# A change to a kernel

A Trainium2 kernel in Tile. Each change is traced through the code before it is run; then its result is given, and at the end why.

## The inputs

From the reference program:

~~~python
kernel_name = 'mk_seq_preln_d1_jaxref_r4_d8db09'
~~~

The reference program's inputs, by name, type and shape:

~~~text
L0_attn_x: float32 [8, 1024, 512]
L0_attn_W_to_kv: float32 [128, 512]
L0_attn_W_compress: float32 [64, 128]
L0_attn_ln_gamma: float32 [64]
L0_attn_ln_beta: float32 [64]
L0_attn_W_q_comp: float32 [64, 64]
L0_attn_W_kv_comp: float32 [128, 64]
L0_attn_W_comp2lat: float32 [128, 64]
L0_attn_W_out_res: float32 [512, 128]
L0_attn_b_out_res: float32 [512]
L0_ffn_W1: float32 [2048, 512]
L0_ffn_W2: float32 [512, 2048]
L0_ffn_W3: float32 [2048, 512]
~~~

## The kernel

This version passes the check below. Lines that stand in the diff are not repeated here, as marked.

~~~python
from contextlib import ExitStack
import numpy as np
import concourse.bass as bass
# ... lines 4 to 10 stand in the diff
AF = mybir.ActivationFunctionType
ALU = mybir.AluOpType
# ... lines 13 to 23 stand in the diff
    tc: tile.TileContext,
    x: bass.AP,
    wkv: bass.AP,
    wcT: bass.AP,
    wqkT: bass.AP,
    wv2: bass.AP,
    gam2: bass.AP,
    bet: bass.AP,
    wc2l: bass.AP,
    woutT: bass.AP,
    bout: bass.AP,
    w1t: bass.AP,
    w3t: bass.AP,
    w2t: bass.AP,
    cosd: bass.AP,
    sind: bass.AP,
    maskd: bass.AP,
    hadd: bass.AP,
    out: bass.AP,
):
# ... lines 44 to 310 stand in the diff
        OS = sp.tile([128, 512], F16, tag="QS", name=f"OS{g}", bufs=2)
# ... lines 312 to 427 stand in the diff
        0.133352146, 0.100000001, 0.0749894157, 0.0562341288, 0.0421696492, 0.0316227786,
        0.0237137359, 0.0177827943, 0.0133352149, 0.00999999978, 0.00749894232, 0.00562341325,
        0.00421696482, 0.00316227786, 0.00237137382, 0.00177827943, 0.00133352145, 0.00100000005,
        0.000749894185, 0.000562341302, 0.000421696488, 0.000316227786, 0.000237137385,
        0.00017782794, 0.00013335215], dtype=np.float32)
    fr = (inv[:, None] * np.arange(T, dtype=np.float32)[None, :]).astype(np.float32)
    fr = np.tile(fr.astype(np.float64), (4, 1))
    cos, sin = np.cos(fr).astype(np.float32), np.sin(fr).astype(np.float32)
    mask = np.where(np.arange(128)[None, :] > np.arange(128)[:, None],
                    np.float32(-1e37), np.float32(0)).astype(np.float32)
    h = np.ones((1, 1), np.float32)
    while h.shape[0] < 128:
        h = np.block([[h, h], [h, -h]])
    return cos, sin, mask, h.astype(np.float32)
def kernel(**inputs):
    import concourse.bacc as bacc
    from concourse.bass_utils import run_bass_kernel_spmd
    i = {k.replace("L0_", ""): np.asarray(v) for k, v in inputs.items()}
    wq, wkvc = i["attn_W_q_comp"], i["attn_W_kv_comp"]
    wk, wv = wkvc[0:64], wkvc[64:128]
    perm = np.r_[32:64, 0:32]
    plain = np.concatenate([wq, wk], 0).T
    rot = np.concatenate([wq[perm], wk[perm]], 0).T
    wqkT = np.stack([plain, rot], 1)
    gam = i["attn_ln_gamma"].reshape(64, 1)
    def blocks(w):
        return w.reshape(16, 128, 4, 128).transpose(0, 3, 2, 1).reshape(2048, 512)
    cos, sin, mask, had = _consts()
    arrs = {
        "x": i["attn_x"].reshape(8192, 512),
        "wkv": i["attn_W_to_kv"],
        "wcT": i["attn_W_compress"].T,
        "wqkT": np.concatenate([wqkT, wqkT], 0),
        "wv2": np.concatenate([wv, wv], 1),
        "gam2": np.concatenate([gam, gam], 0),
        "bet": i["attn_ln_beta"].reshape(64, 1),
        "wc2l": i["attn_W_comp2lat"],
        "woutT": i["attn_W_out_res"].T,
        "bout": i["attn_b_out_res"],
        "w1t": blocks(i["ffn_W1"]),
        "w3t": blocks(i["ffn_W3"]),
        "w2t": i["ffn_W2"].T,
        "cosd": cos,
        "sind": sin,
        "maskd": mask,
        "hadd": had,
    }
    arrs = {k: np.ascontiguousarray(v) for k, v in arrs.items()}
    nc = bacc.Bacc("TRN2", target_bir_lowering=False, num_devices=1, dynamic_dma_scratch_size=256)
    args = [nc.dram_tensor(k, v.shape, F32, kind="ExternalInput").ap() for k, v in arrs.items()]
    args.append(nc.dram_tensor("out", (8192, 512), F32, kind="ExternalOutput").ap())
    with tile.TileContext(nc) as tc:
        tile_latent_attn__then__fwht_ffn(tc, *args)
    r = run_bass_kernel_spmd(nc, [arrs], core_ids=[0])
    return r.results[0]["out"].reshape(8, 1024, 512)
~~~

## The check

Each version is built for the chip and then run in the instruction-level simulator with its race detector on. The run must end, and the outputs must be finite and agree with the reference within bounds. A version can fail by a data race, a semaphore race, a deadlock, NaN or inf, wrong values, a read of memory that it has not written, or a refusal by the build. The simulator fills memory that was never written with NaN and refuses most reads of bytes that still belong to an earlier tile. Tile gives a tile its slot at its first write; tiles of one tag take their slots in the order in which the code first writes them, while other ready work may be reordered; a deadlock over slots is found when the kernel is built. The race detector takes semaphore waits and drains, with what follows from them, as order. Queue order serves between TensorE's matmuls and transposes, except in the row-tile case below; on another engine it does not order a compute instruction's write after an earlier compute instruction's read, whatever the distance. It also counts as data races, when nothing orders them, two engines on one PSUM bank and 32-partition quadrant, reads included; two matmuls from different row tiles of one tiling mode into one bank and quadrant; and two Pool instructions in which different Q7 cores both read or both write the same 16 partitions, the cores being counted from each operand's start partition. A wait on an engine's compute instruction covers its earlier compute instructions. Most reads of SBUF or PSUM bytes last written under another tensor's name are refused, padding included.

## Change 1, to the kernel above

~~~diff
--- before.py
+++ after.py
@@ -4,7 +4,6 @@
 import concourse.tile as tile
 from concourse import bass_isa, mybir
 from concourse._compat import with_exitstack
-from concourse.masks import make_identity
 F16 = mybir.dt.float16
 F32 = mybir.dt.float32
 I32 = mybir.dt.int32
@@ -13,11 +12,17 @@
 AX = mybir.AxisListType
 T = 1024
 D = 512
-NG = 16
+NB = 8
+NCH = 2
+NP = 8
 EPS = 1e-5
-CW = 16.0
+CW = 64.0
 HK = 2.0 ** -22 / (CW * CW)
 NSC = 16.0
+PRODS = {
+    "P1": (0, 0), "P2": (1, 2), "P3": (6, 12), "P4": (2, 10),
+    "P5": (3, 4), "P6": (4, 6), "P7": (5, 8),
+}
 @with_exitstack
 def tile_latent_attn__then__fwht_ffn(
     ctx: ExitStack,
@@ -44,267 +49,310 @@
     nc = tc.nc
     V, S, G, PE = nc.vector, nc.scalar, nc.gpsimd, nc.tensor
     const = ctx.enter_context(tc.tile_pool(name="const", bufs=1))
-    wp = ctx.enter_context(tc.tile_pool(name="wp", bufs=1))
     sp = ctx.enter_context(tc.tile_pool(name="sp", bufs=1))
-    mm = ctx.enter_context(tc.tile_pool(name="mm", bufs=4, space=bass.MemoryType.PSUM))
-    at = ctx.enter_context(tc.tile_pool(name="at", bufs=4, space=bass.MemoryType.PSUM))
+    ps = ctx.enter_context(tc.tile_pool(name="ps", bufs=1, space=bass.MemoryType.PSUM))
+    dr = ctx.enter_context(tc.tile_pool(name="dr", bufs=1, space=bass.MemoryType.DRAM))
+    def bank(name, which="at", shape=(128, 512), dt=F32):
+        return ps.tile(list(shape), dt, tag=which, name=name, bufs={"mm": 5, "at": 3}[which])
     def ftile(name):
-        return sp.tile([128, 512], F32, tag="f", name=name, bufs=7)
+        return sp.tile([128, 512], F32, tag="f", name=name, bufs=6)
+    def gtile(name):
+        return sp.tile([128, 512], F32, tag="ft", name=name, bufs=9)
+    def tmp(shape, name, dt=F32):
+        return sp.tile(shape, dt, tag="hid", name=name, bufs=16)
     def stile(shape, name, dt=F32):
         return sp.tile(shape, dt, tag="s", name=name, bufs=24)
-    def load(shape, src, name, dt=F32, tmp=False):
-        t = sp.tile(shape, dt, tag="f", name=name, bufs=7) if tmp else const.tile(shape, dt, name=name)
+    def hilo(name):
+        return sp.tile([128, 2, 512], F16, tag="sp", name=name, bufs=4)
+    def load(shape, src, name, keep=False):
+        t = const.tile(shape, F32, name=name) if keep else tmp(shape, name)
         nc.sync.dma_start(t, src)
         return t
     xt = {}
-    def load_x(g):
-        for i in range(4):
-            r = g * 512 + i * 128
-            xt[g, i] = sp.tile([128, D], F32, tag="xy", name=f"x{g}_{i}", bufs=9)
-            nc.sync.dma_start(xt[g, i], x[r : r + 128, :])
-    load_x(0)
-    ident = const.tile([128, 128], F16, name="ident")
-    make_identity(nc, ident)
-    wkv_sb = load([128, D], wkv, "wkv_sb", tmp=True)
-    wcT_sb = load([128, 64], wcT, "wcT_sb", tmp=True)
-    wqkT_sb = load([128, 2, 128], wqkT, "wqkT_sb", tmp=True)
-    wv2_sb = load([64, 128], wv2, "wv2_sb", tmp=True)
+    def load_x(b, half):
+        for i in range(4 * half, 4 * half + 4):
+            r = b * T + i * 128
+            xt[b, i] = sp.tile([128, D], F32, tag="xy", name=f"x{b}_{i}", bufs=16)
+            nc.sync.dma_start(xt[b, i], x[r : r + 128, :])
+    load_x(0, 0)
+    wkv_sb = load([128, D], wkv, "wkv_sb")
+    wcT_sb = load([128, 64], wcT, "wcT_sb")
+    wqkT_sb = load([128, 2, 128], wqkT, "wqkT_sb")
+    wv2_sb = load([64, 128], wv2, "wv2_sb")
     gam_sb = load([128, 1], gam2, "gam_sb")
     bet_sb = load([64, 1], bet, "bet_sb")
-    wc2l_sb = load([128, 64], wc2l, "wc2l_sb", tmp=True)
-    cos_sb = load([128, T], cosd, "cos_sb")
-    sin_sb = load([128, T], sind, "sin_sb")
-    mask_sb = load([128, 128], maskd, "mask_sb")
-    had_sb = load([128, 128], hadd, "had_sb")
+    wc2l_sb = load([128, 64], wc2l, "wc2l_sb")
+    load_x(0, 1)
+    wo = load([128, D], woutT, "wo")
+    bo = load([128, D], bout.partition_broadcast(128), "bo")
+    cos_sb = load([128, T], cosd, "cos_sb", True)
+    sin_sb = load([128, T], sind, "sin_sb", True)
+    mask_sb = load([128, 128], maskd, "mask_sb", True)
+    had_sb = load([128, 128], hadd, "had_sb", True)
     nhalf = const.tile([128, 4], F32, name="nhalf")
     V.memset(nhalf, -0.5)
+    phalf = const.tile([128, 2], F32, name="phalf")
+    V.memset(phalf, 0.5)
     ones = const.tile([128, 1], F32, name="ones")
     V.memset(ones, 1.0)
-    def pow2_scale(mx, c, name, n=1):
+    def pow2_scale(mx, c, name, n=1, root=False):
         red = stile([128, n], f"{name}_red")
         G.partition_all_reduce(red, mx, 128, bass_isa.ReduceOp.max)
-        V.tensor_scalar(red, red, 2.0 ** -30, None, ALU.max)
+        V.tensor_scalar(red, red, 2.0 ** -60 if root else 2.0 ** -30, None, ALU.max)
+        if root:
+            G.tensor_tensor(red, red, phalf[:, 0:n], ALU.pow)
         e = stile([128, n], f"{name}_e")
         V.tensor_scalar(e.bitcast(I32), red.bitcast(I32), 0x7F800000, None, ALU.bitwise_and)
         s = stile([128, n], f"{name}_s")
         V.reciprocal(s, e)
-        if c != 1.0:
-            V.tensor_scalar(s, s, c, None, ALU.mult)
+        V.tensor_scalar(s, s, c, None, ALU.mult)
         return e, s
     def absmax(dst, src):
         V.tensor_reduce(dst, src, AX.X, ALU.max, apply_absolute_value=True)
-    psA = at.tile([128, 256], F32, tag="at", name="psA")
-    for k in range(4):
-        PE.matmul(psA[:, k * 64 : k * 64 + 64], wkv_sb[:, k * 128 : k * 128 + 128], wcT_sb,
-                  start=True, stop=True)
-    mA = stile([128, 1], "mA")
-    absmax(mA, psA)
-    _, sA = pow2_scale(mA, 2.0 ** 13, "sA")
-    aH = const.tile([128, 256], F16, name="aH")
-    aL = const.tile([128, 256], F16, name="aL")
-    S.activation(aH, psA, AF.Copy, scale=sA)
-    V.scalar_tensor_tensor(aL, psA, sA, aH, ALU.mult, ALU.subtract)
-    epc = const.tile([128, 1], F32, name="epc")
-    V.tensor_tensor(epc, sA, sA, ALU.mult)
-    V.tensor_scalar(epc, epc, EPS * 65536.0, None, ALU.mult)
-    wg = ftile("wg")
-    wgv = wg[:, 0:256].rearrange("p (a b) -> p a b", a=2)
-    V.tensor_scalar(wg[:, 0:256], wqkT_sb.rearrange("p a b -> p (a b)"), gam_sb, None, ALU.mult)
-    V.tensor_scalar(wgv[:, 1, 0:32], wgv[:, 1, 0:32], -1.0, None, ALU.mult)
-    V.tensor_scalar(wgv[:, 1, 64:96], wgv[:, 1, 64:96], -1.0, None, ALU.mult)
-    wab = ftile("wab")
-    V.tensor_scalar(wab[:, 0:128], wgv[:, 0, :], 0.0, None, ALU.max)
-    V.tensor_scalar(wab[:, 128:256], wgv[:, 0, :], 0.0, None, ALU.min)
-    V.tensor_tensor(wab[:, 0:128], wab[:, 0:128], wab[:, 128:256], ALU.subtract)
-    wrn = ftile("wrn")
-    wrv = wrn[:, 0:128]
-    V.tensor_copy(wrv, wqkT_sb[:, 1, :])
-    V.tensor_scalar(wrv[:, 0:32], wrv[:, 0:32], -1.0, None, ALU.mult)
-    V.tensor_scalar(wrv[:, 64:96], wrv[:, 64:96], -1.0, None, ALU.mult)
-    psB = at.tile([128, 4], F32, tag="at", name="psB")
-    PE.matmul(psB[:, 0:1], wqkT_sb[0:64, 0, :], bet_sb, start=True, stop=True)
-    PE.matmul(psB[:, 1:2], wrv[0:64, :], bet_sb, start=True, stop=True)
-    PE.matmul(psB[:, 2:3], wab[0:64, 0:128], ones[0:64], start=True, stop=True)
-    rb = stile([128, 4], "rb")
-    V.tensor_copy(rb[:, 0:3], psB[:, 0:3])
-    rbd = stile([128, 1], "rbd")
-    absmax(rbd, rb[:, 0:1])
-    V.scalar_tensor_tensor(rbd, rb[:, 2:3], 8.0, rbd, ALU.mult, ALU.add)
-    _, sQ = pow2_scale(rbd, 2.0 ** 13, "sQ")
-    qbias = const.tile([128, 2], F32, name="qbias")
-    V.tensor_scalar(qbias, rb[:, 0:2], sQ, None, ALU.mult)
-    kap = const.tile([128, 1], F32, name="kap")
-    V.reciprocal(kap, sQ)
-    V.tensor_tensor(kap, kap, kap, ALU.mult)
-    V.tensor_scalar(kap, kap, 0.125, None, ALU.mult)
-    wqs = ftile("wqs")
-    V.tensor_scalar(wqs[:, 0:256], wg[:, 0:256], sQ, 1.0 / NSC, ALU.mult, ALU.mult)
-    qwH = const.tile([128, 2, 128], F16, name="qwH")
-    qwL = const.tile([128, 2, 128], F16, name="qwL")
-    V.tensor_copy(qwH.rearrange("p a b -> p (a b)"), wqs[:, 0:256])
-    V.tensor_tensor(qwL.rearrange("p a b -> p (a b)"), wqs[:, 0:256],
-                    qwH.rearrange("p a b -> p (a b)"), ALU.subtract)
-    wo = ftile("wo")
-    nc.sync.dma_start(wo, woutT)
-    V.tensor_tensor(wo, wo, wkv_sb, ALU.add)
-    psY = at.tile([64, 512], F32, tag="at", name="psY")
-    PE.matmul(psY, wc2l_sb, wo, start=True, stop=True)
-    ysb = ftile("ysb")
-    S.copy(ysb[0:64, :], psY)
-    psM = at.tile([128, 512], F32, tag="at", name="psM")
-    PE.matmul(psM, wv2_sb, ysb[0:64, :], start=True, stop=True)
-    m0 = ftile("m0")
-    S.copy(m0[0:64, :], psM[0:64, :])
-    mg = ftile("mg")
-    V.tensor_scalar(mg, psM, gam_sb, None, ALU.mult)
-    mM = stile([128, 1], "mM")
-    absmax(mM, mg)
-    eM, sM = pow2_scale(mM, 2.0 ** 13, "sM")
-    moH = const.tile([128, 512], F16, name="moH")
-    moL = const.tile([128, 512], F16, name="moL")
-    S.activation(moH, mg, AF.Copy, scale=sM)
-    V.scalar_tensor_tensor(moL, mg, sM, moH, ALU.mult, ALU.subtract)
-    im4 = const.tile([128, 1], F32, name="im4")
-    V.tensor_scalar(im4, eM, 2.0 ** -15, None, ALU.mult)
-    betb = ftile("betb")
-    V.tensor_copy(betb[0:64, 0:128], bet_sb.broadcast_to([64, 128]))
-    psb = at.tile([128, 512], F32, tag="at", name="psb")
-    PE.matmul(psb, betb[0:64, 0:128], m0[0:64, :], start=True, stop=True)
-    bo = ftile("bo")
-    nc.sync.dma_start(bo, bout.partition_broadcast(128))
-    brow = const.tile([128, 512], F32, name="brow")
-    V.tensor_tensor(brow, psb, bo, ALU.add)
-    def ln_split_T(src, rs, mu, dst, nm):
-        z = ftile(f"z{nm}")
-        V.tensor_scalar(z, src, mu, rs, ALU.subtract, ALU.mult)
-        zs = sp.tile([128, 2, 512], F16, tag="sp", name=f"zs{nm}", bufs=2)
-        S.copy(zs[:, 0, :], z)
-        G.tensor_tensor(zs[:, 1, :], z, zs[:, 0, :], ALU.subtract)
-        pt = at.tile([128, 2, 4, 128], F16, tag="at", name=f"pt{nm}")
-        for hl in range(2):
-            for k in range(4):
-                PE.transpose(pt[:, hl, k, :], zs[:, hl, k * 128 : k * 128 + 128], ident)
-        V.tensor_copy(dst, pt)
+    def setup():
+        o = {}
+        psA = bank("psA", shape=(128, 256))
+        for k in range(4):
+            PE.matmul(psA[:, k * 64 : k * 64 + 64], wkv_sb[:, k * 128 : k * 128 + 128], wcT_sb,
+                      start=True, stop=True)
+        mA = stile([128, 1], "mA")
+        absmax(mA, psA)
+        _, sA = pow2_scale(mA, 2.0 ** 13, "sA")
+        o["aH"] = const.tile([128, 256], F16, name="aH")
+        o["aL"] = const.tile([128, 256], F16, name="aL")
+        S.activation(o["aH"], psA, AF.Copy, scale=sA)
+        V.scalar_tensor_tensor(o["aL"], psA, sA, o["aH"], ALU.mult, ALU.subtract)
+        epc = const.tile([128, 1], F32, name="epc")
+        V.tensor_tensor(epc, sA, sA, ALU.mult)
+        V.tensor_scalar(epc, epc, EPS * 65536.0, None, ALU.mult)
+        o["epc"] = epc
+        wg = tmp([128, 256], "wg")
+        wgv = wg.rearrange("p (a b) -> p a b", a=2)
+        wrv = tmp([128, 128], "wrv")
+        V.tensor_copy(wrv, wqkT_sb[:, 1, :])
+        for c in (0, 64):
+            V.tensor_scalar(wrv[:, c : c + 32], wrv[:, c : c + 32], -1.0, None, ALU.mult)
+        V.tensor_scalar(wgv[:, 0, :], wqkT_sb[:, 0, :], gam_sb, None, ALU.mult)
+        V.tensor_scalar(wgv[:, 1, :], wrv, gam_sb, None, ALU.mult)
+        wab = tmp([128, 256], "wab")
+        V.tensor_scalar(wab[:, 0:128], wgv[:, 0, :], 0.0, None, ALU.max)
+        V.tensor_scalar(wab[:, 128:256], wgv[:, 0, :], 0.0, None, ALU.min)
+        V.tensor_tensor(wab[:, 0:128], wab[:, 0:128], wab[:, 128:256], ALU.subtract)
+        psB = bank("psB", shape=(128, 4))
+        PE.matmul(psB[:, 0:1], wqkT_sb[0:64, 0, :], bet_sb, start=True, stop=True)
+        PE.matmul(psB[:, 1:2], wrv[0:64, :], bet_sb, start=True, stop=True)
+        PE.matmul(psB[:, 2:3], wab[0:64, 0:128], ones[0:64], start=True, stop=True)
+        rb = stile([128, 4], "rb")
+        V.tensor_copy(rb[:, 0:3], psB[:, 0:3])
+        rbd = stile([128, 1], "rbd")
+        absmax(rbd, rb[:, 0:1])
+        V.scalar_tensor_tensor(rbd, rb[:, 2:3], 8.0, rbd, ALU.mult, ALU.add)
+        _, sQ = pow2_scale(rbd, 2.0 ** 13, "sQ")
+        o["qbias"] = const.tile([128, 2], F32, name="qbias")
+        V.tensor_scalar(o["qbias"], rb[:, 0:2], sQ, None, ALU.mult)
+        kap = const.tile([128, 1], F32, name="kap")
+        V.reciprocal(kap, sQ)
+        V.tensor_tensor(kap, kap, kap, ALU.mult)
+        V.tensor_scalar(kap, kap, 0.125, None, ALU.mult)
+        o["kap"] = kap
+        wqs = tmp([128, 256], "wqs")
+        V.tensor_scalar(wqs, wg, sQ, 1.0 / NSC, ALU.mult, ALU.mult)
+        o["qwH"] = const.tile([128, 2, 128], F16, name="qwH")
+        o["qwL"] = const.tile([128, 2, 128], F16, name="qwL")
+        V.tensor_copy(o["qwH"].rearrange("p a b -> p (a b)"), wqs)
+        V.tensor_tensor(o["qwL"].rearrange("p a b -> p (a b)"), wqs,
+                        o["qwH"].rearrange("p a b -> p (a b)"), ALU.subtract)
+        V.tensor_tensor(wo, wo, wkv_sb, ALU.add)
+        psY = bank("psY", shape=(64, 512))
+        PE.matmul(psY, wc2l_sb, wo, start=True, stop=True)
+        ysb = tmp([64, 512], "ysb")
+        S.copy(ysb, psY)
+        psM = bank("psM")
+        PE.matmul(psM, wv2_sb, ysb, start=True, stop=True)
+        m0 = tmp([64, 512], "m0")
+        S.copy(m0, psM[0:64, :])
+        mg = tmp([128, 512], "mg")
+        V.tensor_scalar(mg, psM, gam_sb, None, ALU.mult)
+        mM = stile([128, 1], "mM")
+        absmax(mM, mg)
+        eM, sM = pow2_scale(mM, 2.0 ** 13, "sM")
+        o["moH"] = const.tile([128, 512], F16, name="moH")
+        o["moL"] = const.tile([128, 512], F16, name="moL")
+        S.activation(o["moH"], mg, AF.Copy, scale=sM)
+        V.scalar_tensor_tensor(o["moL"], mg, sM, o["moH"], ALU.mult, ALU.subtract)
+        o["im4"] = const.tile([128, 1], F32, name="im4")
+        V.tensor_scalar(o["im4"], eM, 2.0 ** -15, None, ALU.mult)
+        betb = tmp([64, 128], "betb")
+        V.tensor_copy(betb, bet_sb.broadcast_to([64, 128]))
+        psb = bank("psb")
+        PE.matmul(psb, betb, m0, start=True, stop=True)
+        o["brow"] = const.tile([128, 512], F32, name="brow")
+        V.tensor_tensor(o["brow"], psb, bo, ALU.add)
+        return o
     def ln_stats(tiles, nm):
         st = stile([128, 4, 6], f"st{nm}")
-        mv = stile([128, 4, 2], f"mv{nm}")
+        mv = const.tile([128, 4, 2], F32, tag=f"mv{nm[0]}", name=f"mv{nm}", bufs=3)
         for i, tl in enumerate(tiles):
             V.bn_stats(st[:, i, :], tl)
             V.bn_aggr(mv[:, i, :], st[:, i, :])
         v4 = stile([128, 4], f"v4{nm}")
         V.tensor_scalar(v4, mv[:, :, 1], EPS, 2.0 ** -16, ALU.add, ALU.mult)
-        rs = stile([128, 4], f"rs{nm}")
+        rs = const.tile([128, 4], F32, tag=f"rs{nm[0]}", name=f"rs{nm}", bufs=3)
         G.tensor_tensor(rs, v4, nhalf, ALU.pow)
         return mv, rs
-    KH, KL, N2, zT = {}, {}, {}, {}
-    def attention(g):
-        half = g % 2
-        if g + 1 < NG:
-            load_x(g + 1)
-        xs = [xt[g, i] for i in range(4)]
+    KH, KL, N2, LN2 = {}, {}, {}, {}
+    def attention(b, half, which="at"):
+        g = f"{b}_{half}"
+        xs = [xt[b, 4 * half + i] for i in range(4)]
         mv, rs = ln_stats(xs, f"a{g}")
-        pc = at.tile([128, 4, 64], F32, tag="at", name=f"pc{g}")
-        for i in range(4):
-            z1 = sp.tile([128, 2, 4, 128], F16, tag="tp", name=f"z1{g}_{i}", bufs=3)
-            ln_split_T(xs[i], rs[:, i : i + 1], mv[:, i, 0:1], z1, f"a{g}_{i}")
-            G.tensor_tensor(xs[i], xs[i], brow, ALU.add)
+        yield
+        pc = None
+        z1s = {}
+        def cproj(i):
             n = 0
             for k in range(4):
-                for zz, ww in ((0, aH), (1, aH), (0, aL)):
-                    PE.matmul(pc[:, i, :], z1[:, zz, k, :], ww[:, k * 64 : k * 64 + 64],
+                for zz, ww in ((0, c["aH"]), (1, c["aH"]), (0, c["aL"])):
+                    PE.matmul(pc[:, i, :], z1s[i][:, zz, k, :], ww[:, k * 64 : k * 64 + 64],
                               start=(n == 0), stop=(n == 11))
                     n += 1
+        for i in range(6):
+            if i == 2:
+                pc = bank(f"pc{g}", which, (128, 4, 64))
+            if i >= 2:
+                cproj(i - 2)
+            if i < 4:
+                z = ftile(f"z{g}_{i}")
+                V.tensor_scalar(z, xs[i], mv[:, i, 0:1], rs[:, i : i + 1], ALU.subtract, ALU.mult)
+                zs = hilo(f"zs{g}_{i}")
+                S.copy(zs[:, 0, :], z)
+                G.tensor_tensor(zs[:, 1, :], z, zs[:, 0, :], ALU.subtract)
+                G.tensor_tensor(xs[i], xs[i], c["brow"], ALU.add)
+                z1s[i] = sp.tile([128, 2, 4, 128], F16, tag="tp", name=f"z1{g}_{i}", bufs=3)
+                nc.sync.dma_start_transpose(z1s[i].rearrange("p a b c -> p (a b) c"),
+                                            zs.rearrange("p a b -> p (a b)"))
+            yield
         st = stile([128, 4, 6], f"stc{g}")
         mc = stile([128, 4, 2], f"mvc{g}")
         for i in range(4):
             V.bn_stats(st[:, i, :], pc[:, i, :])
             V.bn_aggr(mc[:, i, :], st[:, i, :])
         vc = stile([128, 4], f"vc{g}")
-        V.tensor_scalar(vc, mc[:, :, 1], epc, NSC ** -2, ALU.add, ALU.mult)
+        V.tensor_scalar(vc, mc[:, :, 1], c["epc"], NSC ** -2, ALU.add, ALU.mult)
         rc = stile([128, 4], f"rc{g}")
         G.tensor_tensor(rc, vc, nhalf, ALU.pow)
-        nT = sp.tile([128, 512], F16, tag="nT", name=f"nT{g}", bufs=1)
-        pn = at.tile([128, 512], F16, tag="at", name=f"pn{g}")
+        yield
+        nT = sp.tile([128, 4, 128], F16, tag="nT", name=f"nT{g}", bufs=1)
+        n2 = sp.tile([128, 4, 128], F16, tag="n2", name=f"n2{g}", bufs=3)
         for i in range(4):
             nf = sp.tile([128, 64], F32, tag="nf", name=f"nf{g}_{i}", bufs=3)
             V.tensor_scalar(nf, pc[:, i, :], mc[:, i, 0:1], rc[:, i : i + 1], ALU.subtract, ALU.mult)
-            n2 = sp.tile([128, 128], F16, tag="n2", name=f"n2{g}_{i}", bufs=12)
-            V.tensor_copy(n2[:, 0:64], nf)
-            V.tensor_tensor(n2[:, 64:128], nf, n2[:, 0:64], ALU.subtract)
-            N2[half * 4 + i] = n2
-            PE.transpose(pn[:, i * 128 : i * 128 + 128], n2, ident)
-        S.copy(nT, pn)
+            V.tensor_copy(n2[:, i, 0:64], nf)
+            V.tensor_tensor(n2[:, i, 64:128], nf, n2[:, i, 0:64], ALU.subtract)
+        N2[half] = n2
+        nc.sync.dma_start_transpose(nT, n2.rearrange("p a b -> p (a b)"))
+        yield
+        yield
+        pqs = []
+        for r in range(2):
+            pq = bank(f"pq{g}_{r}", which)
+            rhs = nT.rearrange("p a b -> p (a b)")
+            PE.matmul(pq, c["qwH"][:, r, :], rhs, start=True, stop=False)
+            PE.matmul(pq, c["qwL"][:, r, :], rhs, start=False, stop=True)
+            pqs.append(pq)
         qk = []
         for r, tab in ((0, cos_sb), (1, sin_sb)):
-            pq = at.tile([128, 512], F32, tag="at", name=f"pq{g}_{r}")
-            PE.matmul(pq, qwH[:, r, :], nT, start=True, stop=False)
-            PE.matmul(pq, qwL[:, r, :], nT, start=False, stop=True)
             q = ftile(f"q{g}_{r}")
-            V.scalar_tensor_tensor(q, pq, qbias[:, r : r + 1], tab[:, half * 512 : half * 512 + 512],
-                                   ALU.add, ALU.mult)
+            V.scalar_tensor_tensor(q, pqs[r], c["qbias"][:, r : r + 1],
+                                   tab[:, half * 512 : half * 512 + 512], ALU.add, ALU.mult)
             qk.append(q)
+        yield
         G.tensor_tensor(qk[0], qk[0], qk[1], ALU.add)
         q = qk[0]
         QS = sp.tile([128, 512], F16, tag="QS", name=f"QS{g}", bufs=2)
-        kh = sp.tile([128, 512], F16, tag="K", name=f"kh{g}", bufs=6)
-        kl = sp.tile([128, 512], F16, tag="K", name=f"kl{g}", bufs=6)
+        kh = sp.tile([128, 512], F16, tag="K", name=f"kh{g}", bufs=5)
+        kl = sp.tile([128, 512], F16, tag="K", name=f"kl{g}", bufs=5)
         KH[half], KL[half] = kh, kl
+        S.copy(kh[64:128, :], q[64:128, :])
         S.copy(QS[0:64, :], q[0:64, :])
-        S.copy(kh[64:128, :], q[64:128, :])
+        V.tensor_tensor(kl[64:128, :], q[64:128, :], kh[64:128, :], ALU.subtract)
         V.tensor_tensor(QS[64:128, :], q[0:64, :], QS[0:64, :], ALU.subtract)
-        V.tensor_tensor(kl[64:128, :], q[64:128, :], kh[64:128, :], ALU.subtract)
         V.tensor_copy(kh[0:64, :], kh[64:128, :])
         V.tensor_copy(kl[0:64, :], kl[64:128, :])
-        po = at.tile([128, 512], F32, tag="at", name=f"po{g}")
+        yield
         ssum = stile([128, 4, 2], f"ss{g}")
-        for i in range(4):
+        po = None
+        live = {}
+        def scores(i):
             qi = QS[:, i * 128 : i * 128 + 128]
             chunks = [(0, 4), (1, i + 1)] if half else [(0, i + 1)]
             nm = stile([128, 2], f"nm{g}_{i}")
             pss = []
             for ci, (kk, nb) in enumerate(chunks):
                 w = nb * 128
-                ps = at.tile([128, 512], F32, tag="at", name=f"ps{g}_{i}_{ci}")
-                PE.matmul(ps[:, 0:w], qi, KH[kk][:, 0:w], start=True, stop=False)
-                PE.matmul(ps[:, 0:w], qi, KL[kk][:, 0:w], start=False, stop=True)
+                p = bank(f"ps{g}_{i}_{ci}", which)
+                PE.matmul(p[:, 0:w], qi, KH[kk][:, 0:w], start=True, stop=False)
+                PE.matmul(p[:, 0:w], qi, KL[kk][:, 0:w], start=False, stop=True)
                 if ci == len(chunks) - 1:
-                    V.tensor_tensor(ps[:, w - 128 : w], ps[:, w - 128 : w], mask_sb, ALU.add)
-                V.tensor_reduce(nm[:, ci : ci + 1], ps[:, 0:w], AX.X, ALU.max, negate=True)
-                pss.append(ps)
+                    V.tensor_tensor(p[:, w - 128 : w], p[:, w - 128 : w], mask_sb, ALU.add)
+                V.tensor_reduce(nm[:, ci : ci + 1], p[:, 0:w], AX.X, ALU.max, negate=True)
+                pss.append(p)
             bm = stile([128, 1], f"bm{g}_{i}")
             if len(chunks) == 2:
-                V.scalar_tensor_tensor(bm, nm[:, 0:1], nm[:, 1:2], kap, ALU.min, ALU.mult)
+                V.scalar_tensor_tensor(bm, nm[:, 0:1], nm[:, 1:2], c["kap"], ALU.min, ALU.mult)
             else:
-                V.tensor_tensor(bm, nm[:, 0:1], kap, ALU.mult)
-            nblk = sum(c[1] for c in chunks)
-            j = 0
+                V.tensor_tensor(bm, nm[:, 0:1], c["kap"], ALU.mult)
+            pf = []
             for ci, (kk, nb) in enumerate(chunks):
                 w = nb * 128
                 p = ftile(f"p{g}_{i}_{ci}")
-                S.activation(p[:, 0:w], pss[ci][:, 0:w], AF.Exp, bias=bm, scale=kap,
+                S.activation(p[:, 0:w], pss[ci][:, 0:w], AF.Exp, bias=bm, scale=c["kap"],
                              accum_out=ssum[:, i, ci : ci + 1])
-                ph = sp.tile([128, 2, 512], F16, tag="sp", name=f"ph{g}_{i}_{ci}", bufs=2)
+                pf.append((kk, nb, p))
+            live[i] = pf
+        def probs(i):
+            res = []
+            for ci, (kk, nb, p) in enumerate(live[i]):
+                w = nb * 128
+                ph = hilo(f"ph{g}_{i}_{ci}")
                 V.tensor_scalar(ph[:, 0, 0:w], p[:, 0:w], 4096.0, None, ALU.mult)
                 V.scalar_tensor_tensor(ph[:, 1, 0:w], p[:, 0:w], 4096.0, ph[:, 0, 0:w],
                                        ALU.mult, ALU.subtract)
-                pp = at.tile([128, 4, 2, 128], F16, tag="at", name=f"pp{g}_{i}_{ci}")
-                for b in range(nb):
+                pT = sp.tile([128, 2, 4, 128], F16, tag="tp", name=f"pT{g}_{i}_{ci}", bufs=3)
+                if nb == 4:
+                    nc.sync.dma_start_transpose(pT.rearrange("p a b c -> p (a b) c"),
+                                                ph.rearrange("p a b -> p (a b)"))
+                else:
                     for hl in range(2):
-                        PE.transpose(pp[:, b, hl, :], ph[:, hl, b * 128 : b * 128 + 128], ident)
-                pT = sp.tile([128, 4, 2, 128], F16, tag="tp", name=f"pT{g}_{i}_{ci}", bufs=3)
-                S.copy(pT[:, 0:nb], pp[:, 0:nb])
-                for b in range(nb):
+                        nc.sync.dma_start_transpose(pT[:, hl, 0:nb], ph[:, hl, 0:w])
+                res.append((kk, nb, pT))
+            live[i] = res
+        def av(i):
+            nblk = sum(e[1] for e in live[i])
+            j = 0
+            for kk, nb, pT in live[i]:
+                for bk in range(nb):
                     for hl in range(2):
-                        PE.matmul(po[:, i * 128 : i * 128 + 128], N2[kk * 4 + b], pT[:, b, hl, :],
+                        PE.matmul(po[:, i * 128 : i * 128 + 128], N2[kk][:, bk, :], pT[:, hl, bk, :],
                                   start=(j == 0), stop=(j == 2 * nblk - 1))
                         j += 1
+        for i in range(4):
+            scores(i)
+            yield
+            if i >= 1:
+                if i == 1:
+                    po = bank(f"po{g}", which)
+                av(i - 1)
+            probs(i)
+            yield
+        yield
+        av(3)
         rsc = stile([128, 4], f"rsc{g}")
         if half:
             V.tensor_tensor(rsc, ssum[:, :, 0], ssum[:, :, 1], ALU.add)
             V.reciprocal(rsc, rsc)
         else:
             V.reciprocal(rsc, ssum[:, :, 0])
-        V.tensor_scalar(rsc, rsc, im4, None, ALU.mult)
+        V.tensor_scalar(rsc, rsc, c["im4"], None, ALU.mult)
         ot = ftile(f"ot{g}")
         S.copy(ot[0:64, :], po[64:128, :])
         V.tensor_tensor(ot[0:64, :], ot[0:64, :], po[0:64, :], ALU.add)
@@ -312,116 +360,355 @@
         S.activation(OS[0:64, :], ot[0:64, :], AF.Copy, scale=2.0 ** -14)
         V.scalar_tensor_tensor(OS[64:128, :], ot[0:64, :], 2.0 ** -14, OS[0:64, :],
                                ALU.mult, ALU.subtract)
+        yield
         for i in range(4):
-            pf = at.tile([128, 512], F32, tag="at", name=f"pf{g}_{i}")
-            PE.matmul(pf, OS[:, i * 128 : i * 128 + 128], moH, start=True, stop=False)
-            PE.matmul(pf, OS[:, i * 128 : i * 128 + 128], moL, start=False, stop=True)
+            pf = bank(f"pf{g}_{i}", which)
+            PE.matmul(pf, OS[:, i * 128 : i * 128 + 128], c["moH"], start=True, stop=False)
+            PE.matmul(pf, OS[:, i * 128 : i * 128 + 128], c["moL"], start=False, stop=True)
             V.scalar_tensor_tensor(xs[i], pf, rsc[:, i : i + 1], xs[i], ALU.mult, ALU.add)
-        mv, rs = ln_stats(xs, f"f{g}")
-        zt = sp.tile([128, 2, 4, 512], F16, tag="zT", name=f"zT{g}", bufs=2)
+            if i % 2:
+                yield
+        LN2[b, half] = ln_stats(xs, f"f{g}")
+        yield
+    zc = {}
+    def zcgen(b):
+        zc[b] = sp.tile([128, 2, 14, 512], F16, tag="zc", name=f"zc{b}", bufs=1)
         for i in range(4):
-            ln_split_T(xs[i], rs[:, i : i + 1], mv[:, i, 0:1],
-                       zt[:, :, :, i * 128 : i * 128 + 128], f"f{g}_{i}")
-        zT[g] = zt
-    w13, a1, iv, w2, hid = {}, {}, {}, {}, {}
-    def prep13(h):
-        ms = stile([128, 2], f"ms{h}")
+            za, zb = ftile(f"za{b}_{i}"), ftile(f"zb{b}_{i}")
+            for half, z in ((0, za), (1, zb)):
+                mv, rs = LN2[b, half]
+                V.tensor_scalar(z, xt[b, 4 * half + i], mv[:, i, 0:1], rs[:, i : i + 1],
+                                ALU.subtract, ALU.mult)
+            ta, tb = ftile(f"ta{b}_{i}"), ftile(f"tb{b}_{i}")
+            lo_, hi_ = slice(0, 256), slice(256, 512)
+            V.tensor_tensor(ta[:, lo_], zb[:, lo_], za[:, lo_], ALU.subtract)
+            G.tensor_tensor(tb[:, lo_], zb[:, hi_], zb[:, lo_], ALU.subtract)
+            V.tensor_tensor(ta[:, hi_], zb[:, hi_], ta[:, lo_], ALU.subtract)
+            V.tensor_tensor(tb[:, hi_], za[:, hi_], ta[:, hi_], ALU.subtract)
+            yield
+            for n, (src, kb, nk) in enumerate(((za, 0, 4), (ta, 4, 4), (tb, 8, 4), (zb, 12, 2))):
+                h = hilo(f"zs{b}_{i}_{n}")
+                w = nk * 128
+                sv = src[:, 512 - w : 512]
+                S.copy(h[:, 0, 0:w], sv)
+                (G if n % 2 else V).tensor_tensor(h[:, 1, 0:w], sv, h[:, 0, 0:w], ALU.subtract)
+                for hl in range(2):
+                    nc.sync.dma_start_transpose(
+                        zc[b][:, hl, kb : kb + nk, i * 128 : i * 128 + 128], h[:, hl, 0:w])
+                if n == 1:
+                    yield
+            yield
+    wd = {(p, m): dr.tile([128, 3584], F16, name=f"wd{p}_{m}") for p in range(NP) for m in range(2)}
+    wsb = {}
+    gs = {}
+    def wtile(b, p, m):
+        wsb[b, p, m] = sp.tile([128, 2, 7, 2, 128], F16, tag="w13", name=f"w{b}_{p}_{m}", bufs=3)
+        return wsb[b, p, m]
+    def load_w(b, p, m):
+        w = wtile(b, p, m)
+        nc.sync.dma_start(w.rearrange("p a b c d -> p (a b c d)"), wd[p, m])
+    def wscale():
+        ss = const.tile([128, 2, 16], F32, name="wss")
+        for h in range(16):
+            for m, wt in enumerate((w1t, w3t)):
+                r = gtile(f"wn{h}_{m}")
+                nc.sync.dma_start(r, wt[h * 128 : h * 128 + 128, :])
+                S.activation(r, r, AF.Square, accum_out=ss[:, m, h : h + 1])
+                if m:
+                    yield
+        mx = stile([128, 2], "wmx")
+        for m in range(2):
+            V.tensor_reduce(mx[:, m : m + 1], ss[:, m, :], AX.X, ALU.max)
+        e, s = pow2_scale(mx, CW, "ws", 2, root=True)
+        gs["s"] = const.tile([128, 2], F32, name="gs_s")
+        V.tensor_copy(gs["s"], s)
+        gs["a1"] = const.tile([128, 1], F32, name="gs_a1")
+        V.tensor_scalar(gs["a1"], e[:, 0:1], 1.0 / (512.0 * CW), None, ALU.mult)
+        gs["iv"] = const.tile([128, 1], F32, name="gs_iv")
+        V.tensor_scalar(gs["iv"], e[:, 0:1], e[:, 1:2], 32.0, ALU.mult, ALU.mult)
+        yield
+    def prep13(p, m):
+        wt = (w1t, w3t)[m]
         raw = []
-        for m, wt in enumerate((w1t, w3t)):
-            r = ftile(f"wr{h}_{m}")
+        for j in range(2):
+            r = gtile(f"wr{p}_{m}_{j}")
+            h = 2 * p + j
             nc.sync.dma_start(r, wt[h * 128 : h * 128 + 128, :])
-            absmax(ms[:, m : m + 1], r)
             raw.append(r)
-        e, s = pow2_scale(ms, CW, f"w{h}", 2)
-        for m in range(2):
-            wt = wp.tile([128, 2, 4, 128], F16, name=f"w{h}_{m}")
-            hi, lo = (wt[:, j].rearrange("p a b -> p (a b)") for j in range(2))
-            S.activation(hi, raw[m], AF.Copy, scale=s[:, m : m + 1])
-            V.scalar_tensor_tensor(lo, raw[m], s[:, m : m + 1], hi, ALU.mult, ALU.subtract)
-            w13[h, m] = wt
-        a1[h] = const.tile([128, 1], F32, name=f"a1_{h}")
-        V.tensor_scalar(a1[h], e[:, 0:1], 1.0 / (512.0 * CW), None, ALU.mult)
-        iv[h] = const.tile([128, 1], F32, name=f"iv_{h}")
-        V.tensor_scalar(iv[h], e[:, 0:1], e[:, 1:2], 32.0, ALU.mult, ALU.mult)
-    def ffn1(g, h):
-        ps = []
-        for m in range(2):
-            p = mm.tile([128, 512], F32, tag="mm", name=f"gu{g}_{h}_{m}", bufs=4)
-            n = 0
-            for k in range(4):
-                for a, b in ((0, 0), (0, 1), (1, 0)):
-                    PE.matmul(p, w13[h, m][:, a, k, :], zT[g][:, b, k, :],
-                              start=(n == 0), stop=(n == 11))
-                    n += 1
-            ps.append(p)
-        t = ftile(f"t{g}_{h}")
-        S.activation(t, ps[0], AF.Tanh, scale=a1[h])
-        V.scalar_tensor_tensor(t, t, 1.0, ps[0], ALU.add, ALU.mult)
-        V.scalar_tensor_tensor(t, ps[1], HK, t, ALU.mult, ALU.mult)
-        hd = sp.tile([128, 2, 512], F16, tag="hid", name=f"hid{g}_{h}", bufs=17)
-        S.copy(hd[:, 0, :], t)
-        G.tensor_tensor(hd[:, 1, :], t, hd[:, 0, :], ALU.subtract)
-        hid[g, h] = hd
+        yield
+        a11, a12 = raw[0][:, 0:256], raw[0][:, 256:512]
+        a21, a22 = raw[1][:, 0:256], raw[1][:, 256:512]
+        sa, sb = gtile(f"wsa{p}_{m}"), gtile(f"wsb{p}_{m}")
+        w = wtile(0, p, m)
+        hi, lo = (w[:, j].rearrange("p a b c -> p (a b c)") for j in range(2))
+        s = gs["s"][:, m : m + 1]
+        def split(src, o, n):
+            S.activation(hi[:, o : o + n], src, AF.Copy, scale=s)
+            V.scalar_tensor_tensor(lo[:, o : o + n], src, s, hi[:, o : o + n], ALU.mult, ALU.subtract)
+        G.tensor_tensor(sa[:, 0:256], a21, a22, ALU.add)
+        split(raw[0], 0, 512)
+        yield
+        G.tensor_tensor(sa[:, 256:512], sa[:, 0:256], a11, ALU.subtract)
+        split(a22, 512, 256)
+        yield
+        G.tensor_tensor(sb[:, 0:256], a11, a21, ALU.subtract)
+        split(sa, 768, 512)
+        yield
+        V.tensor_tensor(sb[:, 256:512], a12, sa[:, 256:512], ALU.subtract)
+        split(sb, 1280, 512)
+        nc.sync.dma_start(wd[p, m], w.rearrange("p a b c d -> p (a b c d)"))
+        yield
+    w2 = {}
     iw2 = const.tile([128, 1], F32, name="iw2")
     def prep2():
         cur = {}
         for h in range(16):
-            r = ftile(f"w2r{h}")
+            r = gtile(f"w2r{h}")
             nc.sync.dma_start(r, w2t[h * 128 : h * 128 + 128, :])
-            p = mm.tile([128, 512], F32, tag="mm", name=f"hd{h}", bufs=4)
+            p = bank(f"hd{h}", "mm")
             PE.matmul(p, had_sb, r, start=True, stop=True)
-            cur[h] = wp.tile([128, 512], F32, tag="w2", name=f"w2a{h}", bufs=18)
+            cur[h] = sp.tile([128, 512], F32, tag="w2", name=f"w2a{h}", bufs=17)
             S.copy(cur[h], p)
+            yield
         for lv in range(4):
             d = 1 << lv
-            nxt = {}
+            n = 0
             for h in range(16):
                 if h & d:
                     continue
-                for o, op in ((h, ALU.add), (h + d, ALU.subtract)):
-                    nxt[o] = wp.tile([128, 512], F32, tag="w2", name=f"w2b{lv}_{o}", bufs=18)
-                    e = V if (h ^ (h >> 1) ^ (o >> lv)) & 1 else G
-                    e.tensor_tensor(nxt[o], cur[h], cur[h + d], op)
-            cur = nxt
-        mw = stile([128, 16], "mw")
+                t = gtile(f"w2b{lv}_{h}")
+                e = V if n % 3 == 2 else G
+                n += 1
+                e.tensor_tensor(t, cur[h], cur[h + d], ALU.add)
+                e.tensor_tensor(cur[h + d], cur[h], cur[h + d], ALU.subtract)
+                S.copy(cur[h], t)
+                yield
+        mw = const.tile([128, 16], F32, name="mw")
         for h in range(16):
-            V.tensor_scalar(cur[h], cur[h], iv[h], None, ALU.mult)
             absmax(mw[:, h : h + 1], cur[h])
+            if h % 4 == 3:
+                yield
         m1 = stile([128, 1], "m1")
         V.tensor_reduce(m1, mw, AX.X, ALU.max)
-        e, s = pow2_scale(m1, 2.0 ** 13, "sw2")
-        V.tensor_scalar(iw2, e, 2.0 ** -13 / float(np.sqrt(2048.0)), None, ALU.mult)
+        e, s0 = pow2_scale(m1, 2.0 ** 13, "sw2")
+        V.tensor_scalar(iw2, e, gs["iv"], 2.0 ** -13 / float(np.sqrt(2048.0)), ALU.mult, ALU.mult)
+        s = const.tile([128, 1], F32, name="sw2k")
+        V.tensor_copy(s, s0)
+        yield
         for h in range(16):
-            w2[h] = wp.tile([128, 2, 512], F16, tag="w2", name=f"w2f{h}", bufs=18)
+            w2[h] = sp.tile([128, 2, 512], F16, tag="w2", name=f"w2f{h}", bufs=17)
             S.activation(w2[h][:, 0, :], cur[h], AF.Copy, scale=s)
             V.scalar_tensor_tensor(w2[h][:, 1, :], cur[h], s, w2[h][:, 0, :], ALU.mult, ALU.subtract)
-    def ffn2(g):
-        for i in range(4):
-            p = mm.tile([128, 512], F32, tag="mm", name=f"o{g}_{i}", bufs=4)
-            n = 0
-            for h in range(16):
-                for a, b in ((0, 0), (0, 1), (1, 0)):
-                    PE.matmul(p, hid[g, h][:, a, i * 128 : i * 128 + 128], w2[h][:, b, :],
-                              start=(n == 0), stop=(n == 47))
+            if h % 2:
+                yield
+    hid = {}
+    tg = {}
+    later = []
+    def tick():
+        for e in list(later):
+            e[0] -= 1
+        for e in list(later):
+            if e[0] <= 0:
+                later.remove(e)
+                e[1]()
+    def prod(u, nm, bk, start):
+        wi, kb = PRODS[nm]
+        w, z = wsb[u["b"], u["p"], u["m"]], zc[u["b"]]
+        n = 0
+        for k in range(2):
+            for a, q in ((0, 0), (0, 1), (1, 0)):
+                PE.matmul(bk, w[:, a, wi, k, :], z[:, q, kb + k, :],
+                          start=(start and n == 0), stop=(n == 5), skip_group_check=True)
+                n += 1
+    def consume(u, ab, src):
+        b, p = u["b"], u["p"]
+        nm = f"{b}_{p}_{ab}"
+        if u["m"] == 0:
+            t = gtile(f"t{nm}")
+            S.activation(t, src, AF.Tanh, scale=gs["a1"])
+            V.scalar_tensor_tensor(t, t, 1.0, src, ALU.add, ALU.mult)
+            tg[ab, p] = t
+        else:
+            t = tg.pop((ab, p))
+            V.scalar_tensor_tensor(t, src, HK, t, ALU.mult, ALU.mult)
+            hd = sp.tile([128, 2, 512], F16, tag="hid", name=f"hid{nm}", bufs=16)
+            S.copy(hd[:, 0, :], t)
+            G.tensor_tensor(hd[:, 1, :], t, hd[:, 0, :], ALU.subtract)
+            hid[b, p, ab] = hd
+    def p4(u):
+        prod(u, "P4", u["X"], False)
+        later.append([1, lambda: consume(u, "21", u["X"])])
+    def p3(u):
+        prod(u, "P3", u["Z"], False)
+        V.tensor_tensor(u["s2"], u["s2"], u["Z"], ALU.add)
+        later.append([1, lambda: consume(u, "12", u["s2"])])
+    def run_unit(u, prev):
+        nm = f"{u['b']}_{u['p']}_{u['m']}"
+        u["X"] = bank(f"X{nm}", "mm")
+        prod(u, "P1", u["X"], True)
+        s1 = gtile(f"s1{nm}")
+        S.copy(s1, u["X"])
+        yield
+        Y = bank(f"Y{nm}", "mm")
+        prod(u, "P2", Y, True)
+        V.tensor_tensor(s1, s1, Y, ALU.add)
+        later.append([2, lambda: consume(u, "11", s1)])
+        yield
+        if prev:
+            p4(prev)
+            yield
+        prod(u, "P6", u["X"], False)
+        u["s2"] = gtile(f"s2{nm}")
+        S.copy(u["s2"], u["X"])
+        yield
+        u["Z"] = bank(f"Z{nm}", "mm")
+        prod(u, "P5", u["Z"], True)
+        yield
+        if prev:
+            p3(prev)
+            yield
+        prod(u, "P7", u["X"], False)
+        s3 = gtile(f"s3{nm}")
+        S.copy(s3, u["X"])
+        V.tensor_tensor(s3, s3, u["Z"], ALU.add)
+        later.append([2, lambda: consume(u, "22", s3)])
+        yield
+    acc = {}
+    def f2_part(b, i, pairs, first, last):
+        if first:
+            acc[i] = bank(f"o{b}_{i}_{pairs[0]}", "mm")
+        hf = i // 4
+        c0 = (i % 4) * 128
+        n, tot = 0, 6 * len(pairs)
+        for p in pairs:
+            for hb in range(2):
+                h = hid[b, p, "%d%d" % (hb + 1, hf + 1)]
+                for a, q in ((0, 0), (0, 1), (1, 0)):
+                    PE.matmul(acc[i], h[:, a, c0 : c0 + 128], w2[2 * p + hb][:, q, :],
+                              start=(first and n == 0), stop=(last and n == tot - 1))
                     n += 1
-            y = xt[g, i]
-            V.scalar_tensor_tensor(y, p, iw2, y, ALU.mult, ALU.add)
-            r = g * 512 + i * 128
+    def f2_done(b, i, final):
+        y = xt[b, i]
+        V.scalar_tensor_tensor(y, acc[i], iw2, y, ALU.mult, ALU.add)
+        if final:
+            r = b * T + i * 128
             nc.sync.dma_start(out[r : r + 128, :], y)
-    attention(0)
-    for g in range(NG):
-        if g == 0:
-            for h in range(16):
-                prep13(h)
-                ffn1(0, h)
-            prep2()
-            attention(1)
-        else:
-            if g + 1 < NG:
-                attention(g + 1)
-            for h in range(16):
-                ffn1(g, h)
-        ffn2(g)
+    def f2(b, ch, u):
+        pr = list(range(ch * NP // NCH, (ch + 1) * NP // NCH))
+        final = ch == NCH - 1
+        f2_part(b, 0, pr[:2], True, False)
+        yield
+        p4(u)
+        yield
+        f2_part(b, 0, pr[2:-1], False, False)
+        yield
+        p3(u)
+        yield
+        for i in (1, 2):
+            f2_part(b, i, pr[:2], True, False)
+            yield
+            f2_part(b, i, pr[2:-1], False, False)
+            yield
+        for i in range(3):
+            f2_part(b, i, pr[-1:], False, True)
+            f2_done(b, i, final)
+            yield
+        for i in range(3, 8):
+            f2_part(b, i, pr[:2], True, False)
+            yield
+            f2_part(b, i, pr[2:], False, True)
+            f2_done(b, i, final)
+            yield
+    def drain(it):
+        if it is not None:
+            for _ in it:
+                pass
+    def chain(*its):
+        for it in its:
+            yield from it
+    def att_next(b):
+        load_x(b, 0)
+        yield
+        yield
+        yield from attention(b, 0)
+        load_x(b, 1)
+        yield
+        yield
+        yield from attention(b, 1)
+    with tc.manual_schedule():
+        c = setup()
+        a0, a1 = attention(0, 0, "mm"), attention(0, 1, "at")
+        wsc = wscale()
+        w2p = prep2()
+        next(a0)
+        next(a0)
+        more = True
+        while more:
+            more = False
+            for it in (a0, a1, wsc, w2p, w2p):
+                if next(it, 0) is None:
+                    more = more or it in (a0, a1, wsc)
+        drain(wsc)
+        units = [(b, ch, p, m) for b in range(NB) for ch in range(NCH)
+                 for p in range(ch * NP // NCH, (ch + 1) * NP // NCH) for m in range(2)]
+        preps = {0: prep13(0, 0), 1: prep13(0, 1)}
+        z = zcgen(0)
+        more = True
+        while more:
+            more = False
+            for it in (z, preps[0], w2p):
+                if next(it, 0) is None:
+                    more = more or it is not w2p
+        drain(preps[0])
+        prev = None
+        side = None
+        n = 0
+        for q, (b, ch, p, m) in enumerate(units):
+            first = p % (NP // NCH) == 0 and m == 0
+            lastu = (p + 1) % (NP // NCH) == 0 and m == 1
+            if first and ch == 0:
+                drain(side)
+                side = att_next(b + 1) if b + 1 < NB else None
+            if b == 0:
+                pre = preps.get(q + 1)
+                if q + 2 < len(units):
+                    nb, _, np_, nm_ = units[q + 2]
+                    if nb == 0:
+                        preps[q + 2] = prep13(np_, nm_)
+                        next(preps[q + 2])
+                    else:
+                        load_w(nb, np_, nm_)
+            else:
+                pre = None
+                if q + 2 < len(units):
+                    nb, _, np_, nm_ = units[q + 2]
+                    load_w(nb, np_, nm_)
+            u = {"b": b, "p": p, "m": m}
+            for _ in run_unit(u, prev):
+                tick()
+                n += 1
+                if pre is not None:
+                    next(pre, None)
+                if b == 0 and ch == 0:
+                    next(w2p, None)
+                    next(w2p, None)
+                if side is not None and n % 2:
+                    next(side, None)
+            drain(pre)
+            prev = u
+            if lastu:
+                if b == 0 and ch == 0:
+                    drain(w2p)
+                if ch == NCH - 1:
+                    drain(side)
+                    side = zcgen(b + 1) if b + 1 < NB else None
+                for _ in f2(b, ch, u):
+                    tick()
+                    if side is not None:
+                        next(side, None)
+                while later:
+                    tick()
+                prev = None
 def _consts():
     inv = np.array([
         1.0, 0.749894202, 0.562341332, 0.421696514, 0.316227764, 0.237137362, 0.177827939,
~~~

### Trace

1. The hunks, in order.
- Import: `make_identity` goes.
- Constants: `NB`, `NCH`, `NP`, `CW = 64`, `PRODS`.
- Pools, setup, attention: PSUM tags `mm` 5 and `at` 3. SBUF tags `f` 6, `ft` 9, `hid` 16, `sp` 4, `xy` 16, `tp` 3, `nT` 1, `n2` 3, `K` 5. Attention becomes a generator, and PE transposes become `nc.sync.dma_start_transpose`.
- FFN and driver: `zc` 1, `w13` 3, `w2` 17, DRAM tiles `wd`, seven products, generators interleaved under `tc.manual_schedule()`.

2. Does SBUF fit? Bytes per partition in `sp`:
- `f` 12288, `ft` 18432, `hid` 32768, `s` 24×96 = 2304, `sp` 8192, `xy` 32768
- `tp` 6144, `nT` 1024, `n2` 3072, `nf` 768, `QS` 2048, `K` 5120
- `zc` 28672, `w13` 3×7168 = 21504, `w2` 34816

These sum to 209920. In `const` the large tiles take 15360, and the small ones 24×32 + 128 + 64 = 960. The total is 226240. placeholder PSUM takes 5 + 3 = 8 banks.

3. Are the products right?
- Weight indices from the `split` offsets: 0 `a11`, 1 `a12`, 2 `a22`, 3 S1 = a21+a22, 4 S2 = S1−a11, 5 S3 = a11−a21, 6 S4 = a12−S2.
- `zc` blocks: 0 b11, 2 b21, 4 T1 = b12−b11, 6 T2 = b22−T1, 8 T3 = b22−b12, 10 b21−T2, 12 b22. `PRODS` pairs these as the Winograd scheme needs.
- "11" = P1+P2. `s2` = P1+P6, and "12" adds `Z` = P5+P3.
- `s3` adds `Z` before `p3` is traced, so "22" = P1+P6+P7+P5. "21" is `X` after P4, whose sign lies in block 10.
- `f2_part` reads `"%d%d" % (hb + 1, hf + 1)` against `w2[2 * p + hb]`, which matches.

4. Do `start=False` products onto `X` add? The Trainium skill, "PSUM — Partial Sum Buffer", states that the last-matmul flag leaves the written bits set. Only P1 has `start` on `X`, and a PSUM tile owns its bank, so P6, P7 and P4 accumulate.

5. Do the scales cancel? Each source is g·256·CW/e. `a1 = e/(512·CW)` gives tanh(g/2). `HK` leaves silu·u/(32·e1·e3), and `iv = 32·e1·e3` now enters through `iw2`. Scaled weights stay below 128 and four-term sums below 512. z stays below 256·22.6 and four-term sums below 23200, inside fp16. The hidden values are smaller than before, so the low halves lose some bits; the bounds of the check are not printed.

6. Are the new operands legal and written first? The transposes are fp16, 128 partitions, into SBUF, all from SP, so they form one stream. For `nb < 4`, `ph[:, hl, 0:w]` is written before it is read, and `av` reads only `bk < nb`. `G` touches `z`, `zs`, `xs`, `raw`, `cur`, `red` and other tiles, all SBUF. `wd[p, m]` is stored at the end of `prep13`, before the `load_w` that reads it. `gs` is filled by `wsc` before `prep13` first runs.

7. PSUM slots. Half 1 holds `po` and two `ps`: 3 of 3. A unit holds the previous `X` and `Z` plus `X` and `Y`: 4 of 5. In `f2`, `X` and `Z` are consumed before `acc[1]` and `acc[2]` open, which leaves room.

8. Tag `ft` at q = 1. The start holds four raw tiles, t11, previous `s2` and `s3`: 7.
- Step 1: `s1` 8, t22 9, `s3` freed 8, `sa` 9.
- Step 3: t11 and `s1` freed 7, t21 8, `sb` 9. The write of `sb[:, 0:256]` is the last read of `raw[1]`, giving 8.
- Step 4: `s2` 9.

The peak equals `bufs=9`.

9. Tag `tp` in the prologue. Call the `z1s` tiles of `a0` A and those of `a1` B. Each is freed by `cproj(i - 2)` two steps later. Two `next(a0)` calls run the statistics and write A0.
- Round 1: A1; `a1` does its statistics.
- Round 2: `cproj(0)` frees A0, A2 is written, then B0. Live: A1, A2, B0.
- Round 3: `cproj(1)` frees A1, A3 is written. Live: A2, A3, B0. Then `a1` at i = 1 writes B1, a fourth tile against `bufs=3`.

The earliest release is `cproj(2)` of `a0`, in round 4.

10. What lies between? The write of B1 is a transpose issued on `nc.sync`. The rest of round 3 runs `wsc` and then `w2p` for h = 4 and 5: `nc.sync.dma_start(r, w2t[...])`, then `PE.matmul(p, had_sb, r, ...)`. In traced order SP holds B1 before the load of `w2r4`, and PE holds `hd4` before `cproj(2)`. The Trainium skill, "PSUM — Partial Sum Buffer", states that matmuls start and complete in program order. The Trainium skill, "DMA: Bandwidth & Descriptors", places a DMA's wait on the issuing sequencer. B1 waits for `cproj(2)`, which sits behind `hd4`, which waits for `w2r4`, which sits behind B1. The cycle is closed if the queues keep traced order. The body of `tc.manual_schedule()` is not printed. A scheduler that moves ready work past B1 would break the cycle.

11. Tag `w13`. From q = 17, `load_w` for q+2 is traced at the start of unit q. The weights of q−1 stay live until `p3(prev)`, step 6, beside q and q+1, so this is a fourth tile of 3. SP stalls there. `side` advances on alternate steps, so steps 1, 3 and 5 can hold a transpose and the `cproj` or `av` that reads it two side steps later. That matmul precedes `p3` on PE, giving a second cycle of the same form.

12. Tags `zc` and `nT`. The first write of `zc[b+1]` follows `f2` step 2, while `zc[b]` is read by `p3` at step 4. Four `hilo` tiles cover steps 2 and 3, and the matmuls before `p3` need no later DMA, so this only stalls. `nT` of `a1` is written in round 9, after `a0` runs its `pq` matmuls in that round. Tag `hid` holds 16 tiles per chunk, all read by `f2` before the next chunk writes.

13. Weighing. Space, algebra, operands and first writes close. The overrun of `tp` in round 3 comes first, and with queues in traced order it is a certain cycle between SP and PE, met when the kernel is built. The `w13` cycle comes later. Lost precision in `hid` is only possible and ranks last. The forecast is a deadlock over slots; a pass would need the queues reordered despite the manual schedule.

Verdict before the run: it deadlocks (chance of passing: 30 in 100).

### Result

The version deadlocked.

~~~text
DeadlockException: Deadlock detected!
Tile z10_1_1_364 (needed by I-365, InstDmaTransposeAnt from kernel.py::231) is waiting for a slot of tag 'tp' of pool 'sp' (bufs=3); all of that tag's slots are held by z10_0_2_310, z10_0_3_356, z10_1_0_318.
If the tiles on a line above must be live at the same time, raise bufs= for their tag or give some of them another tag.
  line 766, in kernel: with tile.TileContext(nc) as tc:
~~~

## Trying a fix

Step 9 found it: z10_1_1 is B1, the holders z10_0_2, z10_0_3, z10_1_0 are A2, A3, B0, against bufs=3. A repair must trace each release before the next first write; `w13` (step 11), `zc` (step 12) and `ft` at q = 2 slip alike.

~~~diff
--- before.py
+++ after.py
@@ -374,4 +374,6 @@
     def zcgen(b):
         zc[b] = sp.tile([128, 2, 14, 512], F16, tag="zc", name=f"zc{b}", bufs=1)
+        yield
+        yield
         for i in range(4):
             za, zb = ftile(f"za{b}_{i}"), ftile(f"zb{b}_{i}")
@@ -643,4 +645,5 @@
         next(a0)
         next(a0)
+        next(a0)
         more = True
         while more:
@@ -670,18 +673,5 @@
                 drain(side)
                 side = att_next(b + 1) if b + 1 < NB else None
-            if b == 0:
-                pre = preps.get(q + 1)
-                if q + 2 < len(units):
-                    nb, _, np_, nm_ = units[q + 2]
-                    if nb == 0:
-                        preps[q + 2] = prep13(np_, nm_)
-                        next(preps[q + 2])
-                    else:
-                        load_w(nb, np_, nm_)
-            else:
-                pre = None
-                if q + 2 < len(units):
-                    nb, _, np_, nm_ = units[q + 2]
-                    load_w(nb, np_, nm_)
+            pre = preps.get(q + 1)
             u = {"b": b, "p": p, "m": m}
             for _ in run_unit(u, prev):
@@ -696,4 +686,11 @@
                     next(side, None)
             drain(pre)
+            if q + 2 < len(units):
+                nb, _, np_, nm_ = units[q + 2]
+                if nb == 0:
+                    preps[q + 2] = prep13(np_, nm_)
+                    next(preps[q + 2])
+                else:
+                    load_w(nb, np_, nm_)
             prev = u
             if lastu:
~~~

A third `next(a0)` caps `tp` at A2, A3, B0, then A3, B0, B1. Prefetching after `drain(pre)` holds `w13` at 3 and `ft` at 8 of 9; before, t11 at q = 2 was a tenth tile. Two yields put the first write of `zc` after `p3`. SBUF stays at 226240 bytes. `QS` peaks at 2 of 2. The remaining risks are a race or lost precision that the deadlock hid; they weigh less than the counts. Chance of passing: 66 in 100.

The patched version passed the check.

The run confirms that the four hunks together pass the check; none was tested alone, and the patched version was not run on a chip. The patch cures the `tp` fault, giving up some overlap of `a0` and `a1` and earlier prefetches. "must trace each release before" is too strong: by step 12, `zc` only stalls, so its yields add order. By step 2's total, `bufs=4` on `tp` would also fit.

## Why change 1 failed

Tiles of one tag that must be live together need as many slots, and a wait for a slot cannot end when the releasing instruction stands behind the waiting one. The rule is that of the message and of the check. Before the change no attention was interleaved with another: each `z1` tile was written and read by its matmuls within one pass of the loop, so three slots sufficed.

On a chip. The build stops while the instructions are being ordered, so no program exists and nothing reaches a chip.

The trace in hindsight. Step 9 decided it. Step 10 rested on the unprinted `tc.manual_schedule()`; the result settles that nothing was reordered to break the wait, though the cycle through `hd4` is not named.

Step 8 stops at q = 1, and its peak of 9 is false for the kernel. With two further raw tiles loaded at the start of q = 2, `s1` is already a tenth `ft` tile. That one only waits for `s3`, but t11 in step 3 is a tenth again, and the `ft` releases traced after it in that unit begin behind its write on ScalarE: t21 needs `S.copy(hd[:, 0, :], t)`.

Step 11 is false at "From q = 17": the fourth `w13` tile already arises at q = 14, where the first `load_w` takes the third slot and `prep13` then writes the weights of q = 15; at q = 15 `load_w` itself writes the fourth. No run shows whether the overruns of `ft` and `w13` would have deadlocked, since the patch removed them together with the first fault.

The precision doubt of step 5 is settled for the check: the patched version leaves `CW` and `HK` as the change set them, and it passed.

To carry over. When generators interleaved under a manual schedule share a pool tag, add up their live tiles round by round against `bufs`, and follow a pipelined loop past its first units. On an overrun, check whether the releasing instruction waits on the blocked write, through a queue, through data, through a wait for a slot or through any other order; if it does not, the write only stalls.
